# A change to a kernel

A Trainium2 kernel in raw Bass. Each change is traced through the code before it is run; then its result is given, and at the end why.

## The inputs

From the reference program:

~~~python
kernel_name = 'mk_xattn_seq_d1_seqx_r2_6139e0'
~~~

The reference program's inputs, by name, type and shape:

~~~text
x: float32 [4, 1024, 512]
ctx_1024: float32 [4, 1024, 512]
L0_xattn_qkv_w: float32 [1536, 512]
L0_xattn_sa_out_w: float32 [512, 512]
L0_xattn_sa_out_b: float32 [512]
L0_xattn_r_w1: float32 [128, 512]
L0_xattn_r_b1: float32 [128]
L0_xattn_r_w2: float32 [1, 128]
L0_xattn_r_b2: float32 [1]
L0_xattn_ca_in_w: float32 [1536, 512]
L0_xattn_ca_in_b: float32 [1536]
L0_xattn_ca_out_w: float32 [512, 512]
L0_xattn_ca_out_b: float32 [512]
L0_xattn_ff_w1: float32 [2048, 512]
L0_xattn_ff_b1: float32 [2048]
L0_xattn_ff_w2: float32 [512, 2048]
L0_xattn_ff_b2: float32 [512]
L0_xattn_n1_g: float32 [512]
L0_xattn_n1_b: float32 [512]
L0_xattn_n2_g: float32 [512]
L0_xattn_n2_b: float32 [512]
L0_xattn_n3_g: float32 [512]
L0_xattn_n3_b: float32 [512]
~~~

## The kernel

This version passes the check below. Parts that the changes do not touch are left out, as marked.

~~~python
import math
from collections import namedtuple
from contextlib import ExitStack
import concourse.bass as bass
from concourse import mybir
ALU = mybir.AluOpType
ACT = mybir.ActivationFunctionType
AX = mybir.AxisListType
F32 = mybir.dt.float32
F32R = mybir.dt.float32r
BF16 = mybir.dt.bfloat16
P = 128
B, S, D = 4, 1024, 512
# ... lines 14 to 21 left out
HALVES = S // TOK
# ... lines 23 to 31 left out
KB = 1024
SET_AT = (0, 36 * KB, 72 * KB)
PROBS_AT = 108 * KB
# ... lines 35 to 638 left out
            dve.tensor_tensor(x, self.ring[:, self.mix_seq(i, u) % self.RING, :], x, ALU.add).then_inc(self.joined, 1)
            dve.wait_ge(self.joined, n + 1)
            dve.bn_stats(self.stats[:, u, :], x).then_inc(self.measured, 1)
        def aggregate(i):
            dve.wait_ge(self.measured, (i + 1) * SUB)
            for u in range(SUB):
                last = dve.bn_aggr(self.mv[:, u, :], self.stats[:, u, :])
            last.then_inc(self.aggregated, 1)
            dve.wait_ge(self.aggregated, i + 1)
            dve.tensor_scalar_add(self.var[:], self.mv[:, :, 1], EPS).then_inc(self.var_ready, 1)
        def norm(i):
            dve.wait_ge(self.rstd_ready, i + 1)
            if i >= 1:
                dve.wait_ge(self.turned, i * KC)
            for u in range(SUB):
                last = dve.tensor_scalar(self.xn[:, u, :], self.x[:, i % 2, u, :], self.mv[:, u, 0:1],
                                         self.rstd[:, u:u + 1], ALU.subtract, ALU.mult)
            last.then_inc(self.normed, 1)
        def turn(i, c):
            dve.wait_ge(self.turned_out, 2 * (i * KC + c + 1))
            dve.tensor_tensor(self.x_lo[:, c, :], self.xt[:, c, :], self.x_hi[:, c, :].bitcast(F32),
                              ALU.subtract).then_inc(self.x_lo_done, 1)
        dve.tensor_scalar(self.scaled_bias[:], self.q_bias[:], self.chans[0][1], None, ALU.mult).then_inc(self.bias_scaled, 1)
        for u in range(KC):
            dve.wait_ge(self.w_hi_done, u + 1)
            dve.tensor_tensor(self.pieces[u][2], self.pieces[u][3], self.pieces[u][1].bitcast(F32),
                              ALU.subtract).then_inc(self.ow_lo_done, 1)
        self.order(mix, aggregate, norm, turn, lambda i, k: None, beside)
    def tensor(self, pe, beside):
        def bank_free(seq):
            was = seq - self.RING
            mixes = [self.mix_seq(i, u) for i in range(TILES) for u in range(SUB)]
            if was in mixes:
                pe.wait_ge(self.joined, mixes.index(was) + 1)
            elif was >= 0:
                pe.wait_ge(self.hi_ready, was - sum(m < was for m in mixes) + 1)
        def mix(i, u):
            seq, cols = self.mix_seq(i, u), slice(u * P, (u + 1) * P)
            bank_free(seq)
            for c in range(KC):
                if i == 0 and u == 0:
                    pe.wait_ge(self.ow_lo_done, c + 1)
                if u == 0:
                    pe.wait_ge(self.o_lo_done, i * KC + c + 1)
                last = three(pe, self.ring[:, seq % self.RING, :],
                             [(self.o_hi[:, i % 2, c, cols], self.o_lo[:, i % 2, c, cols], self.w_hi[:, 0, c, :],
                               self.w_lo[:, 0, c, :])], c == 0, c == KC - 1)
            last.then_inc(self.filled, 1)
        def turn(i, c):
            n = i * KC + c
            if c == 0:
                pe.wait_ge(self.normed, i + 1)
            if n >= 2:
                pe.wait_ge(self.turned_out, 2 * (n - 1))
            for u in range(SUB):
                last = pe.transpose(self.tr[:, c % 2, u * P:(u + 1) * P], self.xn[:, u, c * P:(c + 1) * P], self.ident[:])
            last.then_inc(self.turned, 1)
        def chan(i, k):
            seq, cols = self.chan_seq(i, k), slice(k * P, (k + 1) * P)
            bank_free(seq)
            if i == 0 and k == 0:
                pe.wait_ge(self.w_lo_done, KC)
            for c in range(KC):
                if k == 0:
                    pe.wait_ge(self.x_lo_done, i * KC + c + 1)
                last = three(pe, self.ring[:, seq % self.RING, :],
                             [(self.w_hi[:, 1, c, cols], self.w_lo[:, 1, c, cols], self.x_hi[:, c, :], self.x_lo[:, c, :])],
                             c == 0, c == KC - 1)
            last.then_inc(self.filled, 1)
        self.order(mix, lambda i: None, lambda i: None, turn, chan, beside)
Programs = namedtuple("Programs", "sync scalar gpsimd vector tensor early_units stored set_left half_left left")
def attention(place, tag, sem, ident, q_hi, q_lo, k_hi, k_lo, v, out, vacated, keep=None, mask_qk=None,
              narrow=False):
    causal = keep is not None
    MAX_ROW = AUG + 1 if causal else AUG
    ROWS = MAX_ROW + 2
    steps = [(h, t, max(0, t * P - h * TOK) if causal else 0) for h in range(HALVES)
             for t in range((h + 1) * TOK // P if causal else KT)]
    last_step = {h: max(n for n, st in enumerate(steps) if st[0] == h) for h in range(HALVES)}
    NS, NBLOCKS = len(steps), len(steps) * HG
# ... lines 719 to 732 stand in the diff
        return k in rests and not (n == N - 1 and k in direct)
    NF, NR = 5, 5
    def home(n, k):
        if k in firsts:
            return (n * len(firsts) + firsts.index(k)) % NF
        return NF + (n * len(rests) + rests.index(k)) % NR
    BANKS = 3
    turns = [("scores", b) for b in range(HG)]
    for n in range(N):
        for k in range(NS):
            for j in range(HG):
                if n * NBLOCKS + (k + 1) * HG + j < N * NBLOCKS:
                    turns.append(("scores", n * NBLOCKS + (k + 1) * HG + j))
                if j == VISIT_HEAD:
                    turns += [("sums", (n - sum_at[h] // NS) * HALVES + h) for h in range(HALVES)
                              if sum_at[h] % NS == k and n >= sum_at[h] // NS]
    turns.append(("sums", N * HALVES - 1))
    turn_of = {what: r for r, what in enumerate(turns)}
    bank_at = lambda what, number: turn_of[what, number] % BANKS
    START = TURN * HG + TURN_HEAD
    busy = [0.0] * NS
    busy[TURN] += 0.6
    for h in range(HALVES):
        busy[(last_step[h] + LATE + 1) % NS] += 0.7
        busy[(sum_at[h] + 1) % NS] += 1.7
    free = []
    for at in range(NBLOCKS):
        k, j = divmod((START + at) % NBLOCKS, HG)
        step_us = 0.3 + 3.1 * (TOK - steps[k][2]) / TOK
        free.append(max(0.1, step_us - busy[k]) / 2 if j in (0, 1) else 0)
    slot_of, acc = [], 0.0
    unit_size = [0.15 + 0.133 * ((u % KT) + 1 if causal else KT) for u in range(UNITS)]
    for u in range(UNITS):
        x, at = acc / sum(unit_size) * sum(free), 0
        while x >= free[at]:
            x -= free[at]
            at += 1
        slot_of.append(START + at - NBLOCKS)
        acc += unit_size[u]
    if not causal:
        slots = []
        for k in range(NS):
            beside = [j for h in range(HALVES) for j in ((0, 1, 2) if sum_at[h] % NS == k else
                                                         (0,) if (sum_at[h] + 1) % NS == k else ())]
            slots += [k * HG + j for j in beside or (0, 1)]
        slot_of = sorted(at if at < START else at - NBLOCKS for at in slots)
        assert len(slot_of) == UNITS
    if causal:
        bank_of = [(0, 1, 2, 3, 0, 2, 0, 2)[u % KT] for u in range(UNITS)]
        reach = [(2, 3, 3, 4, 3, 2, 2, 2)[u % KT] for u in range(UNITS)]
    else:
        bank_of, reach = [u % 2 * 2 for u in range(UNITS)], [2] * UNITS
    def unit_bank(n, u):
        return 0 if narrow and n == 0 else bank_of[u]
    def unit_before(n, u):
        if narrow and n == 0:
            return u
        if narrow and n == 1 and u < 2:
            return UNITS
        return n * UNITS + u + 1 - reach[u]
    next_units = [[[u for u in range(UNITS) if slot_of[u] == k * HG + j] for j in range(HG)] for k in range(NS)]
    later_units = [[[u for u in range(UNITS) if slot_of[u] + NBLOCKS == k * HG + j] for j in range(HG)]
                   for k in range(NS)]
    early_units = [u for u in range(UNITS) if slot_of[u] < 0]
    qs = [place(f"{tag}qs{p}", SET_AT[p], [P, HG, S], F32R) for p in range(SETS)]
    ks = [place(f"{tag}ks{p}", SET_AT[p] + 16 * KB, [P, HG, S], F32R) for p in range(SETS)]
    vs = [place(f"{tag}vs{p}", SET_AT[p] + 32 * KB, [P, KT, P]) for p in range(SETS)]
    probs = place(tag + "probs", PROBS_AT, [P, NF + NR, HG, TOK])
    outs = place(tag + "outs", 188 * KB, [P, HALVES, TOK])
    turned_sums = place(tag + "turned_sums", 192 * KB, [P, TOK])
    neg_max = place(tag + "neg_max", SMALL_AT + 256, [P, UNITS])
    max_hi = place(tag + "max_hi", SMALL_AT + 384, [UNITS, P], F32R)
    max_lo = place(tag + "max_lo", SMALL_AT + 896, [UNITS, P], F32R)
    ones = place(tag + "ones", SMALL_AT + 1408, [P, DH])
    inverse = place(tag + "inverse", SMALL_AT + 1536, [P, TOK // 32])
    nat_ps = place.banks(tag + "nat0", 6, 2), place.banks(tag + "nat1", 0, 2)
    st_ps, pv_ps = place.banks(tag + "st", 2, BANKS), place.banks(tag + "pv", 5, 1)[:, 0, :]
    def nat(first, count):
        return nat_ps[first // 2][:, first % 2:first % 2 + count, :]
    rows_set, rows_made, ones_set = sem("rows_set"), sem("rows_made"), sem("ones_set")
# ... lines 813 to 821 left out
    def sync(sp):
# ... lines 823 to 847 left out
        def main(beside=lambda n, k: None):
            if causal:
# ... lines 850 to 864 left out
    def scalar(act):
# ... lines 866 to 877 left out
        def lead(what, arg=None):
            if what == "fill" and causal:
# ... lines 880 to 894 left out
    def gpsimd(pool):
# ... lines 896 to 923 left out
        def main(beside=lambda n, k: None):
            for n in range(N):
                for k in range(NS):
                    for h in range(HALVES):
                        back, at = divmod(sum_at[h] + 3, NS)
# ... lines 929 to 932 left out
                    if n * NS + k >= LATE and added_by_pool(*divmod(n * NS + k - LATE, NS)):
                        add(*divmod(n * NS + k - LATE, NS))
                    beside(n, k)
            for k in range(NS - LATE, NS):
# ... lines 937 to 941 left out
    def vector(dve):
        def copy_outs(n, h):
            dve.wait_ge(weighed, n * NS + last_step[h] + 1)
# ... lines 945 to 949 left out
        def maximum(n, u):
            keys = ((u % KT) + 1) * P if causal else S
# ... lines 952 to 956 left out
            if causal:
# ... lines 958 to 980 left out
        def lead(what, arg=None):
            if what == "fill":
                dve.wait_ge(rows_set, arg + 1)
                if causal:
# ... lines 985 to 992 left out
        def main(beside=lambda n, k: None):
            for n in range(N):
                for k in range(NS):
                    for h in range(HALVES):
                        back, at = divmod(last_step[h] + LATE + 1, NS)
                        if at == k and n >= back:
                            copy_outs(n - back, h)
                        back, at = divmod(sum_at[h] + 1, NS)
# ... lines 1001 to 1015 left out
    def tensor(pe):
# ... lines 1017 to 1024 left out
        def max_scores(n, u):
            p = n % SETS
            j, t = divmod(u, KT)
            keys = (t + 1) * P if causal else S
            banks = 2 if keys > 512 else 1
            width = keys // banks
            rows = AUG + 1 if causal else AUG
            if u == 0:
                kept = KEPT if causal and p == 2 else 0
                pe.wait_ge(loaded[p], ((n // SETS + 1) * LOADS + kept) * 16)
                if not causal and n < SETS:
# ... lines 1036 to 1060 left out
        def weigh(n, k):
# ... lines 1062 to 1067 left out
            for j in range(HG):
                last = pe.matmul(pv_ps[j * DH:(j + 1) * DH, first:TOK], vs[n % SETS][:, t, j * DH:(j + 1) * DH],
                                 probs[:, home(n, k), j, first:TOK],
                                 start=(t == 0), stop=(k == last_step[h]), skip_group_check=True)
            last.then_inc(weighed, 1)
        def sum_up(n, h):
            rests_of = sum(steps[k][0] <= h and added_by_pool(n, k) for k in rests)
            pe.wait_ge(added, n * len(rests) + rests_of)
            bank_free("sums", n * HALVES + h)
            bank = bank_at("sums", n * HALVES + h)
            tiles = firsts_of[h] + [k for k in rests if steps[k][0] == h and not added_by_pool(n, k)]
            for k in tiles:
                first = steps[k][2] if k in rests else 0
                for j in range(HG):
                    last = pe.matmul(st_ps[j * DH:(j + 1) * DH, bank, first:TOK], ones[:],
                                     probs[:, home(n, k), j, first:TOK], start=(k == tiles[0]),
                                     stop=(k == tiles[-1]), skip_group_check=True)
            last.then_inc(summed, 1)
        def lead(what, arg=None):
            if what == "maxima":
                if causal and arg == 0:
                    pe.wait_ge(rows_made, 2 * KEPT)
                max_scores(0, arg)
            elif what == "turn":
                turn_max(0)
            elif what == "early":
                max_scores(1, arg)
            elif what == "start":
                pe.wait_ge(ones_set, 1)
                for j in range(HG):
                    scores(0, 0, j)
        def main(beside=lambda n, k: None):
            for n in range(N):
                for k in range(NS):
                    for j in range(HG):
                        if k + 1 < NS:
                            scores(n, k + 1, j)
                        elif n < N - 1:
                            scores(n + 1, 0, j)
                        if k == TURN and j == PE_TURN_HEAD and n < N - 1:
                            turn_max(n + 1)
                        if n < N - 1:
                            for u in next_units[k][j]:
                                max_scores(n + 1, u)
                        if n < N - 2:
                            for u in later_units[k][j]:
                                max_scores(n + 2, u)
                        if j == VISIT_HEAD:
                            if n * NS + k >= LATE:
                                weigh(*divmod(n * NS + k - LATE, NS))
                            for h in range(HALVES):
                                back, at = divmod(sum_at[h], NS)
                                if at == k and n >= back:
                                    sum_up(n - back, h)
                    beside(n, k)
            for k in range(NS - LATE, NS):
                weigh(N - 1, k)
            sum_up(N - 1, HALVES - 1)
        return lead, main
    def stored(eng, count):
        for h in range(HALVES):
            eng.wait_ge(out_stored[h], 16 * count)
    def set_left(eng, n):
        eng.wait_ge(weighed, (n + 1) * NS)
    def half_left(eng):
        eng.wait_ge(summed, N * HALVES - 1)
    def left(eng):
        eng.wait_ge(weighed, N * NS)
        eng.wait_ge(summed, N * HALVES)
        eng.wait_ge(outs_copied, N * HALVES)
        eng.wait_ge(sums_turned, N * HALVES)
    return Programs(sync, scalar, gpsimd, vector, tensor, early_units, stored, set_left, half_left, left)
def tail(place, sem, ident, o_src, ow, o_b, x_src, ln_g, ln_b, w1, b1, w2, b2, out, o_ready, before):
    NC = FF // P
    LAG, BANKS, HIDS = 2, 4, 2
    AHEAD = 2
    ow_hi, ow_lo = place("m_ow_hi", 36 * KB, [P, KC, D], F32R), place("m_ow_lo", 44 * KB, [P, KC, D], F32R)
    ow_raw = place("m_ow_raw", 44 * KB, [P, KC, D])
    o_hi, o_lo = place("m_o_hi", 52 * KB, [P, KC, TOK], F32R), place("m_o_lo", 60 * KB, [P, KC, TOK], F32R)
    o = place("m_o", 60 * KB, [P, KC, TOK])
    xn = place("m_xn", 52 * KB, [P, SUB, D])
    o_bias, b2_sb = place("m_o_bias", 68 * KB, [P, D]), place("m_b2", 70 * KB, [P, D])
    x = place("m_x", 72 * KB, [P, 2, SUB, D])
    xt_hi, xt_lo = place("m_xt_hi", 88 * KB, [P, KC, TOK], F32R), place("m_xt_lo", 96 * KB, [P, KC, TOK], F32R)
# ... lines 1152 to 1158 stand in the diff
    w1_lo = [place(f"m_w1_lo{c}", w1_at[c] + 2 * KB, [P, KC, P], F32R) for c in range(NC)]
    w1_raw = [place(f"m_w1_raw{c}", w1_at[c] + 2 * KB, [P, KC, P]) for c in range(NC)]
    w2_hi = [place(f"m_w2_hi{c}", w2_at[c], [P, D], F32R) for c in range(NC)]
    w2_lo = [place(f"m_w2_lo{c}", w2_at[c] + 2 * KB, [P, D], F32R) for c in range(NC)]
    w2_raw = [place(f"m_w2_raw{c}", w2_at[c] + 2 * KB, [P, D]) for c in range(NC)]
    gb, stats, mv = place("m_gb", SMALL_AT, [P, 2, KC]), place("m_stats", SMALL_AT + 32, [P, SUB, 6]), place("m_mv", SMALL_AT + 128, [P, SUB, 2])
    var, rstd, power = (place("m_var", SMALL_AT + 160, [P, SUB]), place("m_rstd", SMALL_AT + 192, [P, SUB]),
                        place("m_power", SMALL_AT + 224, [P, SUB]))
    b1_sb = place("m_b1", SMALL_AT + 1664, [P, NC])
    rings, o_ps = (place.banks("m_ring0", 6, 2), place.banks("m_ring1", 0, 2)), place.banks("m_o_ps", 2, SUB)
    ow_loaded, ow_hi_done, ow_lo_done = [sem(f"ow_loaded{c}") for c in range(KC)], sem("ow_hi_done"), sem("ow_lo_done")
    w_loaded = [sem(f"w_loaded{k}") for k in range(8)]
    w_hi_done, first_lo_done, w_lo_done = sem("w_hi_done"), sem("first_lo_done"), sem("w_lo_done")
    small_loaded = sem("small_loaded")
    o_loaded, o_hi_done, o_lo_done = sem("o_loaded"), sem("o_hi_done"), sem("o_lo_done")
    x_loaded, biased, mixed, joined = [sem(f"x_loaded{k}") for k in range(2)], sem("biased"), sem("mixed"), sem("joined")
    power_set, measured, aggregated, var_ready, rstd_ready = (sem("power_set"), sem("measured"), sem("aggregated"),
                                                             sem("var_ready"), sem("rstd_ready"))
    normed, turned, turned_out, xt_hi_done, xt_lo_done = (sem("normed"), sem("turned"), sem("turned_out"),
                                                          sem("xt_hi_done"), sem("xt_lo_done"))
    rebiased, h_filled, relu_done = sem("rebiased"), sem("h_filled"), sem("relu_done")
    hid_hi_done, hid_lo_done, multiplied = sem("hid_hi_done"), sem("hid_lo_done"), sem("multiplied")
    summed, stored = sem("summed"), sem("stored")
    pieces = []
    for c in range(NC):
        pieces.append((w1.rearrange("(k p) f -> p k f", p=P)[:, :, c * P:(c + 1) * P], w1_hi[c][:], w1_lo[c][:], w1_raw[c][:]))
        pieces.append((w2[c * P:(c + 1) * P, :], w2_hi[c][:], w2_lo[c][:], w2_raw[c][:]))
    SPLIT_AT, BIAS_AT, MIX_AT, JOIN_AT, NORM_AT, REBIAS_AT = 0, 4, 5, 6, 11, 13
    turns = [("mix", u) for u in range(SUB)] + [("turn", k) for k in range(KC)]
    for i in range(TILES):
        for c in range(NC):
            turns.append(("hidden", i * NC + c))
            if i < TILES - 1 and 0 <= c - MIX_AT < SUB:
                turns.append(("mix", (i + 1) * SUB + c - MIX_AT))
        if i < TILES - 1:
            turns += [("turn", (i + 1) * KC + k) for k in range(KC)]
    turn_of = {what: r for r, what in enumerate(turns)}
    bank_at = lambda what, number: rings[turn_of[what, number] % BANKS // 2][:, turn_of[what, number] % 2, :]
    def sync(sp):
        def load_o(i):
            if i >= 1:
                sp.wait_ge(mixed, i * SUB)
            o_ready(sp, i)
            sp.dma_start(o[:], o_src[i // HALVES, i % HALVES]).then_inc(o_loaded, 16)
        def load_x(i):
            if i >= 2:
                sp.wait_ge(stored, (i - 1) * 16)
            sp.dma_start(x[:, i % 2], x_src[i // HALVES, i % HALVES]).then_inc(x_loaded[i % 2], 16)
        def store(i):
            sp.wait_ge(summed, (i + 1) * SUB)
            sp.dma_start(out[i // HALVES, i % HALVES], x[:, i % 2]).then_inc(stored, 16)
        def load_w(u):
            if u >= len(w_loaded):
                sp.wait_ge(w_loaded[u % 8], 16 * (u // 8))
            sp.dma_start(pieces[u][3], pieces[u][0]).then_inc(w_loaded[u % 8], 16)
        def lead(what, arg=None):
            if what == "load":
                load_o(0)
                for c in range(KC):
                    sp.dma_start(ow_raw[:, c, :], ow[c * P:(c + 1) * P, :]).then_inc(ow_loaded[c], 16)
                for dst, src in ((o_bias[:], o_b.partition_broadcast(P)), (gb[:, 0, :], ln_g), (gb[:, 1, :], ln_b),
                                 (b1_sb[:], b1), (b2_sb[:], b2.partition_broadcast(P))):
                    sp.dma_start(dst, src).then_inc(small_loaded, 16)
            elif what == "tokens":
                load_x(0)
            elif what == "weights":
                for u in range(4):
                    load_w(u)
        def main():
            before.left(sp)
            for u in range(4, len(pieces)):
                if u == 28:
                    before.stored(sp, N)
                load_w(u)
                if u == 8:
                    load_o(1)
                    load_x(1)
            for i in range(TILES):
                if i + 2 < TILES:
                    load_o(i + 2)
# ... lines 1239 to 1786 left out
~~~

## The check

Each version is built for the chip and then run in the instruction-level simulator with its race detector on. The run must end, and the outputs must be finite and agree with the reference within bounds. A version can fail by a data race, a semaphore race, a deadlock, NaN or inf, wrong values, a read of memory that it has not written, or a refusal by the build. The simulator fills memory that was never written with NaN and refuses most reads of bytes that still belong to an earlier tile.

## Change 1, to the kernel above

~~~diff
--- before.py
+++ after.py
@@ -719,14 +719,14 @@
     UNITS = HG * KT
     TURN, TURN_HEAD, PE_TURN_HEAD, TURN_BANK = NS - 3, 2, 2 if causal else 3, 2
     groups = ([(0, 4), (4, 2), (6, 2), (8, 4)] if causal else
-              [(0, 3), (3, 3), (6, 2), (8, 3), (11, 3), (14, 2)])
+              [(0, 4), (4, 4), (8, 3), (11, 3), (14, 2)])
     firsts = [k for k, _ in groups]
     rests = [k for k in range(NS) if k not in firsts]
     group_of = [max(g for g, k0 in enumerate(firsts) if k0 <= k) for k in range(NS)]
     firsts_of = {h: [k for k in firsts if steps[k][0] == h] for h in range(HALVES)}
     LATE = 1 if causal else 0
     diagonal = [causal and t * P >= h * TOK for h, t, _ in steps]
-    sum_at = {h: last_step[h] + LATE + 3 for h in range(HALVES)}
+    sum_at = {h: last_step[h] + (LATE + 3 if causal else 4) for h in range(HALVES)}
     VISIT_HEAD = 2
     direct = [k for k in range(NS - LATE - 1, NS) if k in rests]
     def added_by_pool(n, k):
@@ -1152,7 +1152,7 @@
     xt = place("m_xt", 96 * KB, [P, KC, TOK])
     hid_hi, hid_lo = place("m_hid_hi", 104 * KB, [P, HIDS, TOK], F32R), place("m_hid_lo", KEEP_AT, [P, HIDS, TOK], F32R)
     hid = place("m_hid", KEEP_AT, [P, HIDS, TOK])
-    chunk_at = [PROBS_AT + h * 8 * KB for h in (1, 2, 0, 3, 4, 5, 6, 7, 8, 9)] + [k * 8 * KB for k in range(4)] + [188 * KB]
+    chunk_at = [PROBS_AT + h * 8 * KB for h in range(10)] + [k * 8 * KB for k in range(4)] + [188 * KB]
     w1_at = chunk_at + [32 * KB]
     w2_at = [at + 4 * KB for at in chunk_at] + [196 * KB]
     w1_hi = [place(f"m_w1_hi{c}", w1_at[c], [P, KC, P], F32R) for c in range(NC)]
~~~

### Trace

1. Hunks in order.
 - `groups`, non-causal branch: six groups become five. This moves `firsts`, `rests`, `group_of`, `firsts_of`, `home` (slots of `probs`), and the counts behind `added`.
 - `sum_at`, non-causal: `last_step + 0 + 3` becomes `last_step + 4`. It moves the turns of the three `st_ps` banks, `busy`, `slot_of`, and the steps of `sum_up`, of DVE's visit after it and of the pool work. The causal values are unchanged.
 - `chunk_at` in `tail`: probs slots in the order 0..9 instead of 1, 2, 0, 3... It moves `w1_*` and `w2_*`.

2. Shapes: KT = 8, HALVES = 2, so NS = 16 and `last_step` = {0: 7, 1: 15}. HG = 4 (heads of 32 filling P). `firsts` = 0, 4, 8, 11, 14 and `rests` = 1, 2, 3, 5, 6, 7, 9, 10, 12, 13, 15 (11). Does a group cross a half? `firsts_of` gives [0, 4] and [8, 11, 14]; the group of 4 ends at 7 and 8 opens the next. None crosses.

3. First slots: `(n * len(firsts) + firsts.index(k)) % NF` with five firsts is fixed: 0→0, 4→1, 8→2, 11→3, 14→4. Can the slots be freed in time?
 - Half 0 of n is summed at step 11, before (n+1, 0) and (n+1, 4) need slots 0 and 1.
 - Half 1 is summed at 19, which is step 3 of n+1, before (n+1, 8) needs slot 2. Scores run one step ahead, so step 8 is issued at 7, still later than 3.
 No cycle arises. The ScalarE waits that guard reuse are left out.

4. Rest slots: `NF + (n * 11 + index) % 5`. For n = 0 the homes are 5, 6, 7, 8, 9, 5, ... Step 7 (index 5) reuses the slot of step 1. Step 3 of n+1 (index 2) reuses the slot of index 8, step 12 of n. Each reuse needs an add of an earlier step, so none waits on a later sum. The pool's add lines are left out.

5. The `added` wait: `pe.wait_ge(added, n * len(rests) + rests_of)`. At n = 0, h = 0 it is 6 (steps 1, 2, 3, 5, 6, 7), all at least four steps before step 11. At n = 7, h = 1 it is 77 + 11 = 88, every rest of that n. For the last n, step 15 is in `direct`, so the pool adds ten and `tiles` gains 15. The count closes.

6. PE order against `turns`. Both place sums after the score block at j = 2. `turns` uses `sum_at[h] % NS == k and n >= sum_at[h] // NS`; `main` uses `divmod(sum_at[h], NS)` with `n >= back`. Trips: (0, 11) sums half 0, (1, 3) sums number 1, (1, 11) number 2, and the last half is appended and issued after the loop. They agree.

7. Does a moved step leave the loop? DVE takes half 0 at 12 and half 1 at (n+1, 4). The pool takes them at 14 and (n+1, 6). 14 < 16, so half 0 of the last n still falls inside the main loop. Half 1 already needed an epilogue. A sum's bank is next used three turns later, by the score issued at step 12, j = 1; DVE's visit is also at step 12, the same distance as from 10 to 11 before. The position inside DVE's step is left out.

8. Units: steps 11 and 3 give three slots each, 12 and 4 give one each, and the other twelve give two: 6 + 2 + 24 = 32, so the assert holds. START = 13*4+2 = 54. Slots 52 and 53 stay below it, and 56, 57, 60, 61 become early units, four as before. The last unit, at (13, 1), precedes `turn_max` at (13, 3).

9. Tail memory. `lead("weights")` loads pieces 0..3, chunks 0 and 1, and `before.left(sp)` guards only the later ones. Those chunks now lie on slots 0 and 1. `half_left` waits `summed` at `N * HALVES - 1`, which leaves only the last half's sum outstanding. Does that half use slots 0 or 1? Its firsts are on 2, 3 and 4, and its rests on 5..9. PE finished weighing steps 0 and 4 and reading them in `sum_up` before that count; the pool's adds into them are covered by the `added` wait.

10. The old order checked the same way: six firsts with N = 16 give 90 % 5 = 0, so step 14 sat on slot 0, hence 1, 2 first. The new permutation matches the new homes. Chunks 2..9 stay behind `left`. Range(10) covers each slot once, so no two chunks overlap and no space grows.

11. The riskiest access is the early weight DMA onto slots 0 and 1, closed by the fixed `home` of step 3 with `half_left`, although the caller that places that wait is left out. The remaining risk is an unseen guard written for six firsts; the causal case with four firsts uses the same functions, which argues for derived counts. No fault is found, and the forecast is a pass.

Verdict before the run: it passes the check (chance of passing: 85 in 100).

### Result

The version passed the check. It also gave the right result on a Trainium2 chip.

## Why change 1 passed

A near version failed with a data race:

~~~text
RaceCondition: Single-core race (core 0)
WRITE(m_w1_raw1_13639) without proper synchronization with prior op WRITE(e_probs_13582) which is Pool instruction #746, but this WRITE is only synchronized with Pool instructions through #742. The current op is SDMA packets on HWDGE queue of SP (qSPDynamicHW) engines 0,1,2,3,4,5,6,7,8,9,10,11,12,13,14,15 (#773 on engine 0).
Prior Instruction I-18450 :  PL TensorTensor wait:S[l_e_added]>=172 out=[dt.float32@e_probs_13582_set+4096:[[20480, 128], [1, 2048]]] in=[dt.float32@e_probs_13582_set+4096:[[20480, 128], [1, 2048]], dt.float32@e_probs_13582_set+14336:[[20480, 128], [1, 2048]]] op=AluOpType.add  update:S[l_e_added]++1
[cut]
~~~

From that version to this one:

~~~diff
--- before.py
+++ after.py
@@ -1153,5 +1153,5 @@
     hid_hi, hid_lo = place("m_hid_hi", 104 * KB, [P, HIDS, TOK], F32R), place("m_hid_lo", KEEP_AT, [P, HIDS, TOK], F32R)
     hid = place("m_hid", KEEP_AT, [P, HIDS, TOK])
-    chunk_at = [PROBS_AT + h * 8 * KB for h in (1, 2, 0, 3, 4, 5, 6, 7, 8, 9)] + [k * 8 * KB for k in range(4)] + [188 * KB]
+    chunk_at = [PROBS_AT + h * 8 * KB for h in range(10)] + [k * 8 * KB for k in range(4)] + [188 * KB]
     w1_at = chunk_at + [32 * KB]
     w2_at = [at + 4 * KB for at in chunk_at] + [196 * KB]
~~~

The easiest place to break is the early weight load. `lead("weights")` in `tail` loads pieces 0 to 3, chunks 0 and 1, while `before.left(sp)` guards only the later pieces. These chunks lie over `probs` slots, and `half_left` allows the last sum to be outstanding. The slots must therefore not belong to the last half.

With five firsts, `(n * len(firsts) + firsts.index(k)) % NF` is fixed: steps 0 and 4 use slots 0 and 1, while steps 8, 11 and 14 use 2, 3 and 4. `range(10)` puts chunks 0 and 1 on slots 0 and 1, which half 0's last sum has finished reading.

The near version kept `(1, 2, 0, ...)`, so chunk 1 lay on slot 2. Its message shows this: the Pool add writes offset 4096, which is 2 × 2048, slot 2, and reads offset 14336, slot 7. The wait `>=172` fits, with N = 16, 15 × 11 + 7, the add of step 10 into step 8's slot. The old order suited six firsts: 90 % 5 = 0 put half 1 on slots 3, 4 and 0, leaving 1 and 2 free early. The deciding rule comes from the code, and the message confirms the pair. The call that places `half_left` is left out.

The trace in hindsight. Step 9 decided it, with step 10 explaining why the old permutation fitted six firsts. Recounted: 11 rests, 32 units, START 54, four early units, sums at (0, 11) and (1, 3), homes 0 to 4. Steps 3, 4 and 7 leaned on left-out ScalarE, pool and DVE lines, and step 9 on an unseen caller of `half_left`. N = 16 in step 10 is not printed, though the message's 172 agrees with it. The simulator pass settles the doubt about a guard written for six firsts for the simulated run, and the chip's right result shows that run correct there.

To carry over. When a change alters how many tiles share a rotating set of slots, recompute which slots the last half still holds, and check that any load issued before the full release wait lands only on slots already finished.
